# A change to a kernel

A Trainium2 kernel in raw Bass. Each change is traced through the code before it is run; then its result is given, and at the end why.

## The inputs

From the reference program:

~~~python
kernel_name = 'mk_adj_preln_d2_adj_r2_5f3689'
~~~

The reference program's inputs, by name, type and shape:

~~~text
x: float32 [4096, 128]
adj: float32 [4096, 4096]
L0_gnn_weight: float32 [128, 128]
L0_gnn_bias: float32 [128]
L1_gnn_context: float32 [4096, 256]
L1_gnn_W_common: float32 [128, 256]
L1_gnn_w_left: float32 [128]
L1_gnn_b_left: float32 []
L1_gnn_w_right: float32 [128]
L1_gnn_b_right: float32 []
~~~

## The kernel

This version passes the check below. Parts that the changes do not touch are left out, as marked.

~~~python
import math
from contextlib import ExitStack
import concourse.bass as bass
from concourse import mybir
F32 = mybir.dt.float32
F16 = mybir.dt.float16
BF16 = mybir.dt.bfloat16
I8 = mybir.dt.int8
ALU = mybir.AluOpType
ACT = mybir.ActivationFunctionType
AX_X = mybir.AxisListType.X
RMAX = bass.bass_isa.ReduceOp.max
P = 128
Q = 32
NQ = P // Q
L = 4
CH = L * P
XSLOTS = 4
HB = 2
HALVES = L // HB
TSLOTS = 4
XT_AHEAD = 4
BESIDE = 8
LOW, HIGH = range(NQ // 2), range(NQ // 2, NQ)
MIN_NORM2 = 1e-30
MAX_NORM = 1.0 - 1e-5
ARTANH_RIM = 6.103033822758835
ARTANH_CLIP = 1.0 - 1e-7
LN_EPS = 1e-5
SLOPE = 0.2
SCALE = 4096.0
class Steps:
    def __init__(self, eng, sem, base=0):
        self.eng, self.sem, self.base, self.n = eng, sem, base, 0
    def __call__(self, ins):
        self.n += 1
        ins.then_inc(self.sem, 1)
        self.eng.wait_ge(self.sem, self.base + self.n)
def bass_two_graph_layers(nc, x, adj, weight, bias, context, w_common, w_left, b_left, w_right, b_right, out):
    N, D = x.shape
    C = context.shape[1]
    NK = N // P
    NC = N // CH
    TH = NC * HALVES
    GW = 2 * D + 2
    assert D == P and NC % 2 == 0 and NC >= 4 and w_common.shape == (P, C)
    with ExitStack() as ctx:
        def sb(name, shape, dt):
            return ctx.enter_context(nc.sbuf_tensor(name, shape, dt))
        def sem(name):
            return ctx.enter_context(nc.semaphore(name))
        mask = sb("mask", [P, NC, NK, CH], I8)
        h2_room = sb("h2_room", [P, NK * D * 4], I8)
        XT_BYTES = NK * D * 4
        phase_1_bytes = XT_BYTES + XSLOTS * CH * L * 4 + TSLOTS * CH * 4
        phase_2_bytes = 2 * NK * GW * 2 + 3 * 2 * L * CH * 2
        room = sb("room", [P, max(phase_1_bytes, phase_2_bytes) + CH * 4], I8)
# ... lines 58 to 69 left out
        def view(tensor, offset, shape, dt):
            size = {F32: 4, F16: 2, BF16: 2}[dt]
            n = 1
            for s in shape:
                n *= s
            v = tensor[:, offset:offset + n * size].bitcast(dt)
            if len(shape) == 2:
                v = v.rearrange("p (a b) -> p a b", a=shape[0])
            if len(shape) == 3:
                v = v.rearrange("p (a b c) -> p a b c", a=shape[0], b=shape[1])
            return v
        o = 0
        xt = view(room, o, [NK, D], F32)
        o += NK * D * 4
        loaded = view(room, o, [XSLOTS, L * NQ, L * Q], F32)
        o += XSLOTS * CH * L * 4
        turned = view(room, o, [TSLOTS, CH], F32)
        o = room.shape[1] - CH * 4
        support_T = view(room, o, [CH], F32)
        half_slot = L * CH * 2
        nl_at = XT_BYTES
        assert nl_at == 4 * half_slot and (NC - XSLOTS) % XSLOTS == 0
        nl_even = view(room, nl_at, [CH], F32)
        o = nl_at + CH * 4
        G = [None, None]
# ... lines 95 to 113 left out
        def tmp(shape):
            n = 4
            for d in shape:
                n *= d
            place[0] -= n
            assert place[0] >= NK * CH
            return view(scratch, place[0], shape, F32)
# ... lines 121 to 129 left out
        ps = ctx.enter_context(nc.psum_tensor("ps", [P, 8, 512], F32))
# ... lines 131 to 135 left out
        nl_dram = nc.dram_tensor("neg_left", (NK, P), F32, kind="Internal").ap()
        weights_in, context_weights_in = sem("weights_in"), sem("context_weights_in")
        x_in_sem, cx_in = [sem(f"x_loaded_{l}") for l in range(L)], [sem(f"context_loaded_{l}") for l in range(L)]
        zeroed, ident_made, powers_made = sem("ident_zeroed"), sem("ident_made"), sem("powers_made")
        adj_in = [sem(f"adj_loaded_{s}") for s in range(XSLOTS)]
        block_turned, block_multiplied, half_signed = sem("block_turned"), sem("block_multiplied"), sem("half_signed")
        dve_step, pool_step, weight_heads, weights_summed = (sem("dve_step"), sem("pool_step"), sem("weight_heads"),
                                                            sem("weights_summed"))
# ... lines 144 to 152 left out
        tangent_scales, fb_ready, xt_ready = sem("tangent_scales"), sem("fb_ready"), sem("xt_ready")
# ... lines 154 to 173 left out
        def nodes(t):
            return t.rearrange("(s b l q) d -> s b q l d", b=NQ, l=L, q=Q)
        x_n, out_n = nodes(x), nodes(out)
        x_l, cx_l = (t.rearrange("(s b l q) d -> l b q s d", b=NQ, l=L, q=Q) for t in (x, context))
        adj_n = adj.rearrange("(s r p) (g b j) -> s g b p r j", r=CH // Q, p=Q, b=NQ, j=L * Q)
        def pick(view_, c):
            if isinstance(c, int):
                return view_[c]
            v = view_[bass.ds(c, 1)]
            names = "abdefg"[:len(v.shape) - 1]
            return v.rearrange(f"z {' '.join(names)} -> (z {names[0]}) {' '.join(names[1:])}")
        def chunked(eng, chunk):
            chunk(0, 0)
            chunk(1, 1)
            with eng.Fori(1, NC // 2) as pair:
                chunk(pair * 2, 0)
                chunk(pair * 2 + 1, 1)
        def cols(t, start, n):
            return t[:, start:start + n] if isinstance(start, int) else t[:, bass.ds(start, n)]
        def nl_count(c, parity):
            if isinstance(c, int):
                return 16 * (c // 2 + 1)
            return c * 8 + (8 if parity else 16)
        def slot(c, g):
            return g % 3 if isinstance(c, int) and c == 0 else (3, 4, 0, 1)[g % 4]
        def compared_by_dve(c, g):
            return L if isinstance(c, int) and c == 0 and g == 0 else HB
        def by_l(t, l, j=None):
            v = t.rearrange("p (s l) d -> p l s d", l=L)[:, l]
            return v if j is None else v[:, j * L:(j + 1) * L]
        def cols_l(t, l, j=None):
            v = t.rearrange("p (s l) -> p l s", l=L)[:, l]
            return v if j is None else v[:, j * L:(j + 1) * L]
        groups = [(u // 2, u % 2, [L * s + u // 2 for s in range(L * (u % 2), L * (u % 2) + L)])
                  for u in range(NK // L)]
        NG = len(groups)
# ... lines 210 to 212 left out
        def _(sp):
            def load_nodes(t, src, into, blocks):
                for l in range(L):
                    for b in blocks:
                        sp.dma_start(by_l(t, l)[b * Q:(b + 1) * Q], src[l, b]).then_inc(into[l], 16)
            load_nodes(x_in, x_l, x_in_sem, LOW)
            def store_x1(p):
                sp.wait_ge(x1_ready, p + 1)
                os = pick(out_n, p)
                for b in range(NQ):
                    sp.dma_start(os[b], xk[b * Q:(b + 1) * Q]).then_inc(x1_stored, 16)
            def load_x(p):
                if not (isinstance(p, int) and p == 0):
                    sp.wait_ge(x1_stored, p * (16 * NQ))
                    sp.wait_ge(h2_ready, p)
                xs = pick(x_n, p)
                for b in range(NQ):
                    sp.dma_start(xk[b * Q:(b + 1) * Q], xs[b]).then_inc(xk_loaded, 16)
            def load(c, _):
                rows = pick(adj_n, c)
                for g in range(NC):
                    if not (isinstance(c, int) and c == 0 and g < XSLOTS):
                        sp.wait_ge(block_turned, c * NK + L * (g - XSLOTS + 1))
                    for b in LOW:
                        sp.dma_start(loaded[b * Q:(b + 1) * Q, g % XSLOTS], rows[g, b]).then_inc(
                            adj_in[g % XSLOTS], 16)
                    if isinstance(c, int) and c == 0 and g == XSLOTS - 1:
                        load_nodes(cx, cx_l, cx_in, range(NQ))
                    if g == 1 and not (isinstance(c, int) and c < 2):
                        store_x1(c - 2)
                    if g == 3 and not (isinstance(c, int) and c < 1):
                        load_x(c - 1)
            def neg_left_row(c, parity):
                sp.dma_start(nl[parity], (nl_dram[c * L:(c + 1) * L] if isinstance(c, int) else
                                          nl_dram[bass.ds(c * L, L)]).rearrange("(a l) p -> a (l p)", a=1)
                             .broadcast_to([P, CH])).then_inc(nl_loaded[parity], 16)
            chunked(sp, load)
            sp.wait_ge(nl_stored, 16)
            sp.wait_ge(block_turned, NC * NK - (XSLOTS - 1) * L)
            neg_left_row(0, 0)
            store_x1(NC - 2)
            load_x(NC - 1)
            def rows_out(p):
                os = pick(out_n, p)
                for b in range(NQ):
                    sp.dma_start(x1k[b * Q:(b + 1) * Q], os[b]).then_inc(x1_loaded, 16)
                sp.wait_ge(y_ready, p + 1)
                for b in range(NQ):
                    sp.dma_start(os[b], y[b * Q:(b + 1) * Q]).then_inc(out_stored, 16)
            def chunk_of_phase_2(c, parity):
                sp.wait_ge(parts_ready, c * NC - NC)
                neg_left_row(c, parity)
                rows_out(c - 2)
            store_x1(NC - 1)
            neg_left_row(1, 1)
            sp.wait_ge(x1_stored, NC * 16 * NQ)
            sp.wait_ge(rest_ready, NK)
            sp.wait_ge(rest0_ready, NC)
# ... lines 271 to 273 left out
            rows_out(NC - 2)
            for b in range(NQ):
                sp.dma_start(x1k[b * Q:(b + 1) * Q], out_n[NC - 1, b]).then_inc(x1_loaded, 16)
            for l in range(0, L, 2):
                sp.wait_ge(y_ready, NC + l // 2)
                for b in range(NQ):
                    sp.dma_start(out_n[NC - 1, b][:, l:l + 2], y[b * Q:(b + 1) * Q, l:l + 2]).then_inc(out_stored, 16)
            sp.wait_ge(out_stored, (NC + 1) * 16 * NQ)
        @block.gpsimd
        def _(pool):
# ... lines 284 to 299 left out
            def power(dst, src, exponent):
                n = src.shape[1]
                return nc.gpsimd.tensor_tensor(dst, src, exponent.broadcast_to([P, n]), ALU.pow)
            def square_h(u):
                l, j, ks = groups[u]
                pool.wait_ge(h_ready, L * (u + 1))
                nc.gpsimd.tensor_tensor(by_l(x_in, l, j), by_l(h, l, j), by_l(h, l, j), ALU.mult).then_inc(h_squared, 1)
            for l in range(L):
# ... lines 308 to 313 left out
                if 0 < l < L - 1:
                    square_h(l - 1)
            for u in range(NG + 1):
                if L - 2 <= u < NG:
                    square_h(u)
                if u >= 2 and u % 2 == 0:
# ... lines 320 to 327 left out
            def left_or_right(w, part):
                ks = slice(part * BESIDE, (part + 1) * BESIDE)
                if w == 0 and part == 0:
                    pool.wait_ge(v_copied, 1)
                    pool.wait_ge(roots_asked, 1)
                    for l in range(L):
                        pool.wait_ge(cx_in[l], 16 * NQ)
                side(nc.gpsimd.tensor_tensor(products, cx[:, ks, :],
                                             v_rows[:, w, :].unsqueeze(1).broadcast_to([P, BESIDE, C]), ALU.mult))
# ... lines 337 to 341 left out
            def sums_and_rows():
                side(tt(r_col[:], lr[:, 1, :], wlr[:, 3:4].broadcast_to([P, NK]), ALU.add))
                side(tt(lr[:, 0, :], lr[:, 0, :], wlr[:, 2:3].broadcast_to([P, NK]), ALU.add))
                side(tt(neg_l, constants[:, 2:3].broadcast_to([P, NK]), lr[:, 0, :], ALU.subtract))
                pool.dma_start(nl_dram.rearrange("k p -> p k"), neg_l, allow_slow_non_contiguous=True).then_inc(
                    nl_stored, 16)
            def largest():
                for k in range(1, NK):
                    so_far = r_col[:, 0:1] if k == 1 else extreme[:, k % 2:k % 2 + 1]
                    side(nc.gpsimd.tensor_scalar(extreme[:, 1 - k % 2:2 - k % 2], r_col[:, k:k + 1], so_far, None,
                                                 ALU.max))
                nc.gpsimd.partition_all_reduce(extreme[:, 2:3], extreme[:, NK % 2:NK % 2 + 1], P, RMAX).then_inc(
                    rmax_all, 1)
                pool.wait_ge(rmax_all, 1)
            def exponents():
                R = extreme[:, 2:3].broadcast_to([P, NK])
                pool.wait_ge(nl_stored, 16)
                side(tt(a_col, lr[:, 0, :], R, ALU.add))
                side(tt(s1_col, r_col[:], R, ALU.subtract))
                side(tt(b_col, a_col, constants[:, 0:1].broadcast_to([P, NK]), ALU.mult))
                side(tt(s0_col, s1_col, constants[:, 0:1].broadcast_to([P, NK]), ALU.mult))
                nc.gpsimd.tensor_scalar(lr[:, 0, :], a_col, 0.0, None, ALU.max)
                side(nc.gpsimd.tensor_scalar(extreme, a_col, 0.0, SLOPE, ALU.min, ALU.mult))
                side(tt(lr[:, 0, :], lr[:, 0, :], extreme, ALU.add))
                side(tt(a_col, a_col, lr[:, 0, :], ALU.subtract))
                side(tt(b_col, b_col, lr[:, 0, :], ALU.subtract))
            def exponentials(n):
                two = factors[:, 2 * n:2 * n + 2, :].rearrange("p a k -> p (a k)")
                side(nc.gpsimd.tensor_tensor(two, euler[:].broadcast_to([P, 2 * NK]), two, ALU.pow))
                if n == 1:
                    nc.gpsimd.tensor_tensor(two, two, constants[:, 1:2].broadcast_to([P, 2 * NK]), ALU.mult).then_inc(
                        factors_ready, 1)
# ... lines 374 to 376 left out
            def beside(n=1):
                for _ in range(n):
                    if parts:
                        f, args = parts.pop(0)
                        f(*args)
            pool.wait_ge(xt_ready, NK)
            beside()
            def norms(p):
                pool.wait_ge(sums_ready, p + 1)
                nc.gpsimd.tensor_tensor(post[:, 8:16], post[:, 0:8], powers[:], ALU.pow).then_inc(norms_ready, 1)
            def inverse_std(p):
                pool.wait_ge(var_ready, p + 1)
                nc.gpsimd.tensor_tensor(post[:, 48:52], post[:, 40:44], powers[:, 0:L], ALU.pow).then_inc(std_ready, 1)
# ... lines 390 to 414 left out
            def last_steps(c, parity):
                step = Steps(pool, pool_step, c)
                pool.wait_ge(recip_ready, c + 1)
                if not (isinstance(c, int) and c == 0):
                    pool.wait_ge(out_stored, c * (16 * NQ))
                step(nc.gpsimd.tensor_tensor(y, summed[:, :, 0:D], summed[:, :, D:2 * D], ALU.add))
                ins = nc.gpsimd.tensor_tensor(y, y, post[:, 52:52 + L].unsqueeze(2).broadcast_to([P, L, D]), ALU.mult)
                ins.then_inc(summed_read, 1)
                pool.wait_ge(y_relu, c + 1)
                pool.wait_ge(x1_loaded, c * (16 * NQ) + 16 * NQ)
                nc.gpsimd.tensor_tensor(y, y, x1k, ALU.add).then_inc(y_ready, 1)
            last_steps(0, 0)
# ... lines 427 to 432 left out
        def _(pe):
# ... lines 434 to 437 left out
            pe.matmul(ps_W[:, P:P + 1], W_in, hb_colv, start=True, stop=True).then_inc(small_turned, 1)
            for u in range(NG + 1):
                if u < NG:
                    pe.wait_ge(h_ready, L * (u + 1))
                    if u >= 2:
# ... lines 443 to 461 left out
            def turn_support(p):
                pe.wait_ge(support_copied, p + 1)
                if not (isinstance(p, int) and p == 0):
                    pe.wait_ge(relu_ready, p)
                    pe.wait_ge(u_squared, p)
                for l in range(L):
                    mm = pe.transpose(support[:, l, :], support_T[:, l * P:(l + 1) * P], ident[:])
                mm.then_inc(support_turned, 1)
            def product(c, parity):
                number = isinstance(c, int)
                if not number or c >= 2:
                    pe.wait_ge(support_copied, c - 1)
                for k in range(NK):
                    pe.wait_ge(block_turned, c * NK + k + 1)
                    if number and c == 0:
                        pe.wait_ge(xt_ready, k + 1)
                    pe.matmul(acc[parity], xt[:, k, :], turned[:, k % TSLOTS, :],
                              start=(k == 0), stop=(k == NK - 1)).then_inc(block_multiplied, 1)
                    if k == 2 and not (number and c == 0):
                        turn_support(c - 1)
            chunked(pe, product)
            turn_support(NC - 1)
            def attend(c, parity):
                number = isinstance(c, int)
                for g in range(NC):
                    pe.wait_ge(parts_ready, c * NC + g + 1)
                    for t in range(L):
                        if g == 0 and not (number and c == 0):
                            pe.wait_ge(rows_taken, c * L + t - L + 1)
                        if g == 0 and number and c == 0:
                            if t == 0:
                                pe.wait_ge(weight_cols, 1)
                            if t == 2:
                                pe.wait_ge(sums_ready, NC)
                        for kk in range(L):
                            k = g * L + kk
                            if number and c == 0 and t == 0:
                                pe.wait_ge(rest_ready, k + 1)
                                pe.wait_ge(rest0_ready, g + 1)
# ... lines 501 to 509 left out
        def _(act):
# ... lines 511 to 513 left out
            def load_high(rows, g):
                for b in HIGH:
                    act.dma_start(loaded[b * Q:(b + 1) * Q, g % XSLOTS], rows[g, b]).then_inc(adj_in[g % XSLOTS], 16)
            for l in range(L):
                for b in HIGH:
                    act.dma_start(by_l(x_in, l)[b * Q:(b + 1) * Q], x_l[l, b]).then_inc(x_in_sem[l], 16)
            for g in range(XSLOTS):
                load_high(adj_n[0], g)
            def copy_hT(u):
                act.wait_ge(hT_turned, u + 1)
                if u >= 2:
                    act.wait_ge(mx_done, u - 1)
                nc.scalar.activation(hT[:, u % 2, :], ps_hT[u % 2], ACT.Copy).then_inc(hT_copied, 1)
            def copy_mx(u):
                l, j, ks = groups[u]
                act.wait_ge(mx_done, u + 1)
                nc.scalar.activation(by_l(mx, l, j).rearrange("p (n a) d -> p n a d", a=2), ps_mx[u % 2],
                                     ACT.Copy).then_inc(mx_copied, 1)
            for u, (l, j, ks) in enumerate(groups):
                act.wait_ge(affine_ready, l + 1)
                for k in ks:
                    nc.scalar.activation(h[:, k, :], x_in[:, k, :], ACT.Relu, bias=sv[:, 3, k:k + 1],
                                         scale=sv[:, 2, k:k + 1]).then_inc(h_ready, 1)
                if u == 0:
                    act.wait_ge(bias_powers, 1)
                    nc.scalar.activation(post[:, 2:3], post[:, 1:2], ACT.Tanh).then_inc(bias_tanh, 1)
                if u == 1:
                    act.wait_ge(small_turned, 2)
                    nc.scalar.activation(WT, ps_W, ACT.Copy).then_inc(wt_copied, 1)
                if u >= 1:
                    copy_hT(u - 1)
                if u >= 2:
                    copy_mx(u - 2)
            copy_hT(NG - 1)
            copy_mx(NG - 2)
            copy_mx(NG - 1)
            act.wait_ge(powers_made, 1)
            for n, (asked, count, fn, row, rows, done) in enumerate((
                    (roots_asked, 1, ACT.Sqrt, 5, 2, roots_done), (act_asked, 1, ACT.Ln, 8, 2, act_done),
                    (act_asked, 2, ACT.Tanh, 11, 1, act_done), (roots_asked, 2, ACT.Sqrt, 5, 1, roots_done),
                    (act_asked, 3, ACT.Ln, 8, 2, act_done))):
                nc.scalar.activation(table_cells[:, n:n + 1], powers[:, L:L + 1], fn)
                act.wait_ge(asked, count)
                nc.scalar.activation(sv[:, row:row + rows, :], sv[:, row:row + rows, :], fn).then_inc(done, 1)
                if n == 0:
                    act.wait_ge(v_made, 1)
                    nc.scalar.activation(v_rows.rearrange("p a b -> p (a b)"), ps_v, ACT.Copy).then_inc(v_copied, 1)
            def bias_part(k):
                if k >= XT_AHEAD:
                    act.wait_ge(xt_ready, k - XT_AHEAD + 1)
                nc.scalar.activation(fb[:, k % XT_AHEAD, :], hb, ACT.Copy, scale=sv[:, 14, k:k + 1]).then_inc(
                    fb_ready, 1)
            act.wait_ge(tangent_scales, 1)
            for k in range(XT_AHEAD):
                bias_part(k)
            def post_steps(p):
                row = p * L
                def copy():
                    act.wait_ge(block_multiplied, p * NK + NK)
                    if not (isinstance(p, int) and p == 0):
                        act.wait_ge(support_turned, p)
                    nc.scalar.activation(support_T[:], acc_of[0], ACT.Copy).then_inc(support_copied, 1)
                def squares():
                    act.wait_ge(relu_ready, p + 1)
                    nc.scalar.activation(sq1, support, ACT.Square).then_inc(u_squared, 1)
                    nc.scalar.activation(sq2, relu_u[:], ACT.Square).then_inc(relu_squared, 1)
                def tanh():
                    act.wait_ge(shrunk_ready, p + 1)
                    nc.scalar.activation(post[:, 28:32], post[:, 24:28], ACT.Tanh).then_inc(tanh_ready, 1)
                def normed():
                    act.wait_ge(norm2_ready, p + 1)
                    if isinstance(p, int) and p == NC - 1:
                        act.wait_ge(rest0_ready, 1)
                    for l in range(L):
                        dst = (h2[:, row + l, :] if isinstance(p, int) else
                               h2[:, bass.ds(row + l, 1), :].rearrange("p o d -> p (o d)"))
                        ins = nc.scalar.activation(dst, xk[:, l, :], ACT.Relu, bias=post[:, 36 + l:37 + l],
                                                   scale=post[:, 48 + l:49 + l])
                    ins.then_inc(h2_ready, 1)
                return {0: copy, 4: squares, 8: tanh, 15: normed}
            acc_of = [None]
            def signs(c, parity):
                number = isinstance(c, int)
                acc_of[0] = acc[1 - parity]
                steps = {} if number and c == 0 else post_steps(c - 1)
                mc = mask[:, c] if number else mask[:, bass.ds(c, 1)].rearrange("p o k i -> p (o k) i")
                rows = pick(adj_n, c)
                further = None if number and c == NC - 1 else adj_n[c + 1] if number else pick(adj_n, c + 1)
                for half in range(TH):
                    act.wait_ge(block_turned, c * NK + HB * (half + 1))
                    slots = half % HALVES * HB
                    nc.scalar.activation(mc[:, half * HB:(half + 1) * HB, :], turned[:, slots:slots + HB, :],
                                         ACT.Sign).then_inc(half_signed, 1)
                    if number and c == 0:
                        for k in range(XT_AHEAD + half * HB, min(NK, XT_AHEAD + (half + 1) * HB)):
                            bias_part(k)
                    if half in steps:
                        steps[half]()
                    if half % HALVES == HALVES - 1:
                        tile = half // HALVES + XSLOTS
                        if tile < NC:
                            load_high(rows, tile)
                        elif further is not None:
                            load_high(further, tile - NC)
            for c in range(NC):
                signs(c, c % 2)
            acc_of[0] = acc[1]
            last = post_steps(NC - 1)
            last[0]()
            act.wait_ge(half_signed, NC * TH)
            def heads(g):
                act.wait_ge(h2_ready, g + 1)
                for k in range(g * L, g * L + L):
                    nc.scalar.activation(G[1][:, k, 0:D], h2[:, k, :], ACT.Copy,
                                         scale=s1_col[:, k:k + 1]).then_inc(head_ready, 1)
            def edges(c, parity):
                number = isinstance(c, int)
                mc = mask[:, c] if number else mask[:, bass.ds(c, 1)].rearrange("p o k i -> p (o k) i")
                for g in range(NC):
                    if number and c == 0 and g:
                        heads(g)
                    if number and c == 0:
                        if g >= 3:
                            act.wait_ge(parts_used, g - 2)
                    elif number and c == 1 and g < 2:
                        act.wait_ge(edges_ready, NC)
                    elif g == 3:
                        act.wait_ge(rows_summed, c * L)
                    else:
                        act.wait_ge(parts_used, c * (NC - 1) + g - 3 if g > 3 else
                                    c * (NC - 1) - (NC - 1) + g + 5)
                    nc.scalar.activation(neg[slot(c, g)], mc[:, g * L:(g + 1) * L, :], ACT.Relu,
                                         scale=4.0).then_inc(edges_ready, 1)
                    if g == (1 if number else 2) and not (number and c == 0):
                        scale_rows(c - 1)
                    if g == 0:
                        act.wait_ge(nl_loaded[parity], nl_count(c, parity))
                    ins = None
                    for kk in range(compared_by_dve(c, g), L):
                        k = g * L + kk
                        ins = nc.scalar.activation(pos[slot(c, g)][:, kk, :], nl[parity], ACT.Sign, scale=-1.0,
                                                   bias=r_col[:, k:k + 1])
                    if ins is not None:
                        ins.then_inc(signs_ready, 1)
                    if number and c == 0 and g == 0:
                        heads(g)
                        last[4]()
                    if number and c == 0 and g in (2, 6):
                        last[8 if g == 2 else 15]()
                    if g == NC // 2 and not (number and c == 0):
                        relu_rows(c - 1)
            def relu_rows(p):
                act.wait_ge(summed_read, p + 1)
                nc.scalar.activation(y, y, ACT.Relu).then_inc(y_relu, 1)
            def scale_rows(p):
                for t in range(L):
                    act.wait_ge(rows_summed, p * L + t + 1)
                    if not (isinstance(p, int) and p == 0 and t < 2):
                        act.wait_ge(rows_taken, p * L + t - 1)
                    nc.scalar.activation(neg_part[:, t % 2, :], ps[:, 2 * t, 0:GW], ACT.Copy,
                                         scale=cols(b_col, p * L + t, 1)).then_inc(neg_scaled, 1)
            chunked(act, edges)
            scale_rows(NC - 1)
        @block.vector
        def _(dve):
            v = nc.vector
            step = Steps(dve, dve_step)
            def affine0(l):
                dve.wait_ge(rstd0_ready, l + 1)
                v.scalar_tensor_tensor(out=cols_l(sv[:, 3, :], l), in0=by_l(mv0, l)[:, :, 0], scalar=-1.0,
                                       in1=cols_l(sv[:, 2, :], l), op0=ALU.mult, op1=ALU.mult).then_inc(
                    affine_ready, 1)
            for l in range(L):
                dve.wait_ge(x_in_sem[l], 16 * NQ)
                ks = range(l, NK, L)
                for k in ks:
                    ins = v.bn_stats(stats0[:, k, :], x_in[:, k, :])
                if l >= 1:
                    affine0(l - 1)
                step(ins)
                for k in ks:
                    ins = v.bn_aggr(mv0[:, k, :], stats0[:, k, :])
                step(ins)
                v.tensor_scalar(cols_l(sv[:, 0, :], l), by_l(mv0, l)[:, :, 1], LN_EPS, None, ALU.add).then_inc(
                    var0_ready, 1)
                if l == 1:
                    dve.wait_ge(bias_tanh, 1)
                    step(v.scalar_tensor_tensor(out=post[:, 4:5], in0=post[:, 2:3], scalar=MAX_NORM,
                                                in1=post[:, 3:4], op0=ALU.min, op1=ALU.mult))
                    v.tensor_scalar(hb_colv, b_colv, post[:, 4:5], None, ALU.mult).then_inc(bias_ready, 1)
                if l == 0:
                    dve.wait_ge(weights_in, 16 * 3)
                    step(v.tensor_tensor(b_sq, bias_b, bias_b, ALU.mult))
                    step(v.reduce_sum(post[:, 0:1], b_sq, AX_X))
                    v.tensor_scalar(post[:, 0:1], post[:, 0:1], MIN_NORM2, None, ALU.max).then_inc(bias_summed, 1)
            affine0(L - 1)
            step(v.tensor_scalar(hb, bias_b, post[:, 4:5], None, ALU.mult))
            step(v.tensor_tensor(b_sq, hb, hb, ALU.mult))
            step(v.reduce_sum(post[:, 5:6], b_sq, AX_X))
            b2 = post[:, 5:6]
            def turn_block(c, k):
                g, l = k // L, k % L
                if l == 0:
                    dve.wait_ge(adj_in[g % XSLOTS], c * (16 * NQ * NC // XSLOTS) + 16 * NQ * (g // XSLOTS + 1))
                if not (isinstance(c, int) and c == 0 and k < TSLOTS):
                    dve.wait_ge(block_multiplied, c * NK + k - TSLOTS + 1)
                    if k % HB == 0:
                        dve.wait_ge(half_signed, c * TH + (k - TSLOTS) // HB + 1)
                v.transpose(
                    turned[:, k % TSLOTS, :].rearrange("p (l b i) -> p b l i", l=L, b=NQ),
                    loaded[:, g % XSLOTS, :, l * Q:(l + 1) * Q].rearrange("p (b l) q -> p b l q", b=NQ)).then_inc(
                    block_turned, 1)
            for u in range(NG + 2):
                if u < NG:
                    l, j, ks = groups[u]
                    dve.wait_ge(h_squared, u + 1)
                    v.reduce_sum(cols_l(sv[:, 5, :], l, j), by_l(x_in, l, j), AX_X)
                if NG - TSLOTS <= u < NG:
                    turn_block(0, u - (NG - TSLOTS))
                if u >= 2:
                    l, j, ks = groups[u - 2]
                    if u % 2 == 0:
                        dve.wait_ge(mx_squared, u // 2)
                    else:
                        dve.wait_ge(mx_copied, u - 1)
                        dve.wait_ge(h_squared, u - 1)
                        got = by_l(mx, l, j)[:, :, 0:D]
                        step(v.tensor_tensor(by_l(h, l, j), got, got, ALU.mult))
                    ins = v.reduce_sum(cols_l(sv[:, 6, :], l, j), by_l(h, l, j), AX_X)
            step(ins)
            HN, MN, P1, X2, T1, T2 = (sv[:, n, :] for n in (5, 6, 10, 12, 13, 14))
            MB = mx[:, :, D]
            def artanh_over(n, inv, dst, cap, asked):
                lo, hi = sv[:, 8, :], sv[:, 9, :]
                p, q, s, m = sv[:, 15, :], sv[:, 20, :], sv[:, 21, :], sv[:, 22, :]
                step(v.tensor_scalar(p, n, cap, None, ALU.min))
                v.tensor_scalar(lo, p, 1.0, None, ALU.add)
                v.tensor_scalar(hi, p, -1.0, 1.0, ALU.mult, ALU.add).then_inc(act_asked, 1)
                step(v.tensor_tensor(q, p, p, ALU.mult))
                step(v.tensor_scalar(s, q, 1.0 / 13, None, ALU.mult))
                for c in (1 / 11, 1 / 9, 1 / 7, 1 / 5, 1 / 3):
                    step(v.scalar_tensor_tensor(out=s, in0=s, scalar=c, in1=q, op0=ALU.add, op1=ALU.mult))
                v.tensor_scalar(m, p, 0.3, None, ALU.is_lt)
                step(v.scalar_tensor_tensor(out=s, in0=s, scalar=1.0, in1=p, op0=ALU.add, op1=ALU.mult))
                dve.wait_ge(act_done, asked)
                step(v.tensor_tensor(lo, lo, hi, ALU.subtract))
                step(v.scalar_tensor_tensor(out=s, in0=lo, scalar=-0.5, in1=s, op0=ALU.mult, op1=ALU.add))
                step(v.tensor_tensor(s, s, m, ALU.mult))
                step(v.scalar_tensor_tensor(out=lo, in0=lo, scalar=0.5, in1=s, op0=ALU.mult, op1=ALU.add))
                step(v.tensor_tensor(dst, lo, inv, ALU.mult))
            v.tensor_scalar(sv[:, 5:7, :], sv[:, 5:7, :], MIN_NORM2, None, ALU.max).then_inc(roots_asked, 1)
            dve.wait_ge(roots_done, 1)
            step(v.reciprocal(sv[:, 24:26, :], sv[:, 5:7, :]))
            artanh_over(HN, sv[:, 24, :], T1, ARTANH_CLIP, 1)
            v.tensor_tensor(sv[:, 11, :], T1, MN, ALU.mult).then_inc(act_asked, 1)
            dve.wait_ge(act_done, 2)
            step(v.tensor_scalar(P1, sv[:, 11, :], MAX_NORM, None, ALU.min))
            step(v.tensor_tensor(X2, P1, P1, ALU.mult))
            step(v.tensor_tensor(P1, P1, sv[:, 25, :], ALU.mult))
            XY = sv[:, 16, :]
            step(v.tensor_tensor(XY, P1, MB, ALU.mult))
            step(v.tensor_scalar(XY, XY, 2.0, 1.0, ALU.mult, ALU.add))
            A, B, DEN = sv[:, 17, :], sv[:, 18, :], sv[:, 19, :]
            v.tensor_scalar(A, XY, b2, None, ALU.add)
            v.tensor_scalar(B, X2, -1.0, 1.0, ALU.mult, ALU.add)
            step(v.scalar_tensor_tensor(out=DEN, in0=X2, scalar=b2, in1=XY, op0=ALU.mult, op1=ALU.add))
            step(v.tensor_scalar(DEN, DEN, 1e-15, None, ALU.max))
            step(v.reciprocal(DEN, DEN))
            v.tensor_tensor(B, B, DEN, ALU.mult)
            step(v.tensor_tensor(A, A, P1, ALU.mult))
            step(v.tensor_tensor(A, A, DEN, ALU.mult))
            step(v.tensor_tensor(T1, MN, A, ALU.mult))
            step(v.tensor_tensor(T1, T1, T1, ALU.mult))
            step(v.tensor_tensor(T2, A, B, ALU.mult))
            step(v.tensor_tensor(T2, T2, MB, ALU.mult))
            step(v.scalar_tensor_tensor(out=T1, in0=T2, scalar=2.0, in1=T1, op0=ALU.mult, op1=ALU.add))
            step(v.tensor_tensor(T2, B, B, ALU.mult))
            step(v.scalar_tensor_tensor(out=HN, in0=T2, scalar=b2, in1=T1, op0=ALU.mult, op1=ALU.add))
            v.tensor_scalar(HN, HN, MIN_NORM2, None, ALU.max).then_inc(roots_asked, 1)
            dve.wait_ge(roots_done, 2)
            step(v.reciprocal(sv[:, 24, :], HN))
            artanh_over(HN, sv[:, 24, :], T1, MAX_NORM, 3)
            v.tensor_tensor(T2, B, T1, ALU.mult)
            v.tensor_tensor(T1, A, T1, ALU.mult).then_inc(tangent_scales, 1)
            dve.wait_ge(tangent_scales, 1)
            def tangent(k):
                dve.wait_ge(fb_ready, k + 1)
                v.scalar_tensor_tensor(out=xt[:, k, :], in0=mx[:, k, 0:D], scalar=T1[:, k:k + 1],
                                       in1=fb[:, k % XT_AHEAD, :], op0=ALU.mult, op1=ALU.add).then_inc(xt_ready, 1)
            POST = 6
            def post_steps(p):
                first = isinstance(p, int) and p == 0
                chain = Steps(dve, dve_step, p * POST + step.n)
                UI, RN, INV, F, VN, TH_, TF, CO = (post[:, a:b] for a, b in (
                    (8, 12), (12, 16), (16, 20), (20, 24), (24, 28), (28, 32), (32, 36), (56, 60)))
                def relu():
                    dve.wait_ge(support_turned, p + 1)
                    v.tensor_scalar(relu_u[:], support, 0.0, None, ALU.max).then_inc(relu_ready, 1)
                def sums_u():
                    dve.wait_ge(u_squared, p + 1)
                    v.reduce_sum(post[:, 0:4], sq1, AX_X)
                def sums_relu():
                    dve.wait_ge(relu_squared, p + 1)
                    chain(v.reduce_sum(post[:, 4:8], sq2, AX_X))
                    v.tensor_scalar(post[:, 0:8], post[:, 0:8], MIN_NORM2, None, ALU.max).then_inc(sums_ready, 1)
                def shrink():
                    dve.wait_ge(norms_ready, p + 1)
                    chain(v.tensor_scalar(F, UI, ARTANH_RIM, 1.0, ALU.mult, ALU.min))
                    v.tensor_tensor(VN, F, RN, ALU.mult).then_inc(shrunk_ready, 1)
                def coefficient():
                    dve.wait_ge(tanh_ready, p + 1)
                    v.reciprocal(INV, VN)
                    chain(v.scalar_tensor_tensor(out=TF, in0=TH_, scalar=MAX_NORM, in1=F, op0=ALU.min, op1=ALU.mult))
                    chain(v.tensor_tensor(CO, TF, INV, ALU.mult))
                def residual(ls):
                    if ls[0] == 0:
                        dve.wait_ge(xk_loaded, p * (16 * NQ) + 16 * NQ)
                    for l in ls:
                        ins = v.scalar_tensor_tensor(out=xk[:, l, :], in0=relu_u[:, l, :], scalar=CO[:, l:l + 1],
                                                     in1=xk[:, l, :], op0=ALU.mult, op1=ALU.add)
                    if ls[-1] == L - 1:
                        ins.then_inc(x1_ready, 1)
                def spread(ls):
                    if ls[0] == 0:
                        dve.wait_ge(x1_ready, p + 1)
                    for l in ls:
                        ins = v.bn_stats(stats[:, l, :], xk[:, l, :])
                    if ls[-1] == L - 1:
                        chain(ins)
                def variance():
                    v.memset(post[:, 61:62], 0.0)
                    for l in range(L):
                        ins = v.bn_aggr(mv[:, l, :], stats[:, l, :])
                    chain(ins)
                    v.tensor_scalar(post[:, 40:44], mv[:, :, 1], LN_EPS, None, ALU.add).then_inc(var_ready, 1)
                def affine():
                    dve.wait_ge(std_ready, p + 1)
                    if not first:
                        dve.wait_ge(h2_ready, p)
                    v.scalar_tensor_tensor(out=post[:, 36:40], in0=mv[:, :, 0], scalar=-1.0, in1=post[:, 48:52],
                                           op0=ALU.mult, op1=ALU.mult).then_inc(norm2_ready, 1)
                return {7: relu, 12: sums_u, 13: sums_relu, 17: shrink, 20: coefficient,
                        21: lambda: residual((0, 1)), 22: lambda: residual((2, 3)), 23: lambda: spread((0, 1)),
                        24: lambda: spread((2, 3)), 25: variance, 29: affine}
            def turn(c, parity):
                number = isinstance(c, int)
                steps = {} if number and c == 0 else post_steps(c - 1)
                for k in range(NK):
                    if not (number and c == 0 and k < TSLOTS):
                        turn_block(c, k)
                    if number and c == 0:
                        tangent(k)
                    if k in steps:
                        steps[k]()
            chunked(dve, turn)
            last = [f for _, f in sorted(post_steps(NC - 1).items())]
            def compare(c, parity, g):
                if isinstance(c, int) and c == 0 and g == 0:
                    dve.wait_ge(block_multiplied, (NC - 1) * NK + NK // 2)
                    dve.wait_ge(nl_loaded[0], 16)
                else:
                    dve.wait_ge(edges_ready, c * NC + g + 1)
                for kk in range(compared_by_dve(c, g)):
                    k = g * L + kk
                    ins = v.tensor_scalar(pos[slot(c, g)][:, kk, :], nl[parity], r_col[:, k:k + 1], -1.0,
                                          ALU.is_le, ALU.add)
                ins.then_inc(compared, 1)
            compare(0, 0, 0)
            dve.wait_ge(block_multiplied, NC * NK)
            dve.wait_ge(half_signed, NC * TH)
            dve.wait_ge(factors_ready, 1)
            for w, s_col in ((0, s0_col), (1, s1_col)):
                ins = v.tensor_copy(G[w][:, :, 2 * D], s_col[:])
            ins.then_inc(weight_heads, 1)
            dve.wait_ge(weight_heads, 1)
            for w, s_col in ((0, s0_col), (1, s1_col)):
                ins = v.tensor_tensor(G[w][:, :, 2 * D + 1], s_col[:], G[w][:, :, 2 * D], ALU.subtract)
            ins.then_inc(weight_cols, 1)
            last.pop(0)()
            def rests(g, part):
                first = g * L + part * HB if g else 0
                for k in range(first, g * L + (part + 1) * HB) if g or part else ():
                    dve.wait_ge(head_ready, k + 1)
                    v.scalar_tensor_tensor(out=G[1][:, k, D:2 * D], in0=h2[:, k, :], scalar=s1_col[:, k:k + 1],
                                           in1=G[1][:, k, 0:D], op0=ALU.mult, op1=ALU.subtract).then_inc(
                        rest_ready, 1)
            def split(c, parity):
                number = isinstance(c, int)
                if not (number and c == 0):
                    dve.wait_ge(nl_loaded[parity], nl_count(c, parity))
                ahead = not (number and c == 0)
                if ahead:
                    compare(c, parity, 0)
                for g in range(NC):
                    pos_g, neg_g = pos[slot(c, g)], neg[slot(c, g)]
                    if not ahead and g:
                        compare(c, parity, g)
                    if not ahead:
                        rests(g, 0)
                    dve.wait_ge(edges_ready, c * NC + g + 1)
                    if ahead or g:
                        dve.wait_ge(signs_ready, c * NC + g)
                    dve.wait_ge(compared, c * NC + g + 1)
                    v.tensor_tensor(pos_g, pos_g, neg_g, ALU.add).then_inc(coded, 1)
                    if not ahead:
                        rests(g, 1)
                    rows_at = 0 if number and c == 1 else 1
                    if ahead and g + 1 < NC and not rows_at <= g <= 1:
                        compare(c, parity, g + 1)
                    dve.wait_ge(coded, c * NC + g + 1)
                    v.tensor_scalar(neg_g, pos_g, 3.0, None, ALU.is_equal)
                    v.tensor_scalar(pos_g, pos_g, 4.0, None, ALU.is_ge).then_inc(parts_ready, 1)
                    if not ahead:
                        for _ in range({0: 2, 1: 1, 2: 3, 3: 3, 4: 1}.get(g, 0)):
                            last.pop(0)()
                    if g == rows_at and ahead:
                        take_rows(c - 1)
                    if ahead and g <= 1 and g >= rows_at:
                        compare(c, parity, g + 1)
            def take(p, t):
                if t == 0 and not (isinstance(p, int) and p == 0):
                    dve.wait_ge(summed_read, p)
                dve.wait_ge(neg_scaled, p * L + t + 1)
                v.scalar_tensor_tensor(out=summed[:, t, :], in0=ps[:, 2 * t + 1, 0:GW],
                                       scalar=cols(a_col, p * L + t, 1), in1=neg_part[:, t % 2, :],
                                       op0=ALU.mult, op1=ALU.add).then_inc(rows_taken, 1)
            def take_rows(p):
                for t in range(L):
                    take(p, t)
                dve.wait_ge(rows_taken, p * L + L)
                v.tensor_tensor(post[:, 56:60], summed[:, :, 2 * D], summed[:, :, 2 * D + 1], ALU.add).then_inc(
                    weights_summed, 1)
                dve.wait_ge(weights_summed, p + 1)
                v.reciprocal(post[:, 52:56], post[:, 56:60]).then_inc(recip_ready, 1)
            chunked(dve, split)
            final = Steps(dve, final_step)
            for l in range(0, L, 2):
                take(NC - 1, l)
                take(NC - 1, l + 1)
                if l == 0:
                    dve.wait_ge(out_stored, (NC - 1) * (16 * NQ))
                two = slice(l, l + 2)
                dve.wait_ge(rows_taken, (NC - 1) * L + l + 2)
                v.tensor_tensor(post[:, 56 + l:58 + l], summed[:, two, 2 * D], summed[:, two, 2 * D + 1], ALU.add)
                final(v.tensor_tensor(y[:, two], summed[:, two, 0:D], summed[:, two, D:2 * D], ALU.add))
                final(v.reciprocal(post[:, 52 + l:54 + l], post[:, 56 + l:58 + l]))
                for n in (l, l + 1):
                    ins = v.tensor_scalar(y[:, n], y[:, n], post[:, 52 + n:53 + n], 0.0, ALU.mult, ALU.max)
                final(ins)
                dve.wait_ge(x1_loaded, NC * (16 * NQ))
                v.tensor_tensor(y[:, two], y[:, two], x1k[:, two], ALU.add).then_inc(y_ready, 1)
_INS = ['x', 'adj', 'L0_gnn_weight', 'L0_gnn_bias', 'L1_gnn_context', 'L1_gnn_W_common', 'L1_gnn_w_left',
        'L1_gnn_b_left', 'L1_gnn_w_right', 'L1_gnn_b_right']
_OUTS = [((4096, 128), 'float32')]
def kernel(**inputs):
    import numpy as _np
    import concourse.bacc as _bacc
    from concourse import mybir as _mybir
    from concourse.bass_utils import run_bass_kernel_spmd as _run
    nc = _bacc.Bacc("TRN2", target_bir_lowering=False, num_devices=1)
    arrays, args = {}, []
    for name in _INS:
        a = _np.ascontiguousarray(inputs[name])
        if a.ndim == 0 or name.endswith(("b_left", "b_right")):
            a = a.reshape(1, 1)
        arrays[f"in_{name}_dram"] = a
        args.append(nc.dram_tensor(f"in_{name}_dram", a.shape, _mybir.dt.from_np(a.dtype), kind="ExternalInput").ap())
    for i, (shape, dtype) in enumerate(_OUTS):
        dt = _mybir.dt.from_np(_np.dtype(dtype))
        args.append(nc.dram_tensor(f"out_{i}_dram", shape, dt, kind="ExternalOutput").ap())
    bass_two_graph_layers(nc, *args)
    r = _run(nc, [arrays], core_ids=[0])
    return r.results[0]["out_0_dram"]
~~~

## The check

Each version is built for the chip and then run in the instruction-level simulator with its race detector on. The run must end, and the outputs must be finite and agree with the reference within bounds. A version can fail by a data race, a semaphore race, a deadlock, NaN or inf, wrong values, a read of memory that it has not written, or a refusal by the build. The simulator fills memory that was never written with NaN and refuses most reads of bytes that still belong to an earlier tile. The race detector takes semaphore waits and drains, with what follows from them, as order. Queue order serves between TensorE's matmuls and transposes, except in the row-tile case below; on another engine it does not order a compute instruction's write after an earlier compute instruction's read, whatever the distance. It also counts as data races, when nothing orders them, two engines on one PSUM bank and 32-partition quadrant, reads included; two matmuls from different row tiles of one tiling mode into one bank and quadrant; and two Pool instructions in which different Q7 cores both read or both write the same 16 partitions, the cores being counted from each operand's start partition. A wait on an engine's compute instruction covers its earlier compute instructions. Most reads of SBUF or PSUM bytes last written under another tensor's name are refused, padding included.

## Change 1, to the kernel above

~~~diff
--- before.py
+++ after.py
@@ -711,25 +711,24 @@
             step(v.tensor_tensor(b_sq, hb, hb, ALU.mult))
             step(v.reduce_sum(post[:, 5:6], b_sq, AX_X))
             b2 = post[:, 5:6]
-            def turn_block(c, k):
+            def turn_pair(c, k):
                 g, l = k // L, k % L
                 if l == 0:
                     dve.wait_ge(adj_in[g % XSLOTS], c * (16 * NQ * NC // XSLOTS) + 16 * NQ * (g // XSLOTS + 1))
                 if not (isinstance(c, int) and c == 0 and k < TSLOTS):
-                    dve.wait_ge(block_multiplied, c * NK + k - TSLOTS + 1)
-                    if k % HB == 0:
-                        dve.wait_ge(half_signed, c * TH + (k - TSLOTS) // HB + 1)
+                    dve.wait_ge(block_multiplied, c * NK + k - TSLOTS + HB)
+                    dve.wait_ge(half_signed, c * TH + (k - TSLOTS) // HB + 1)
                 v.transpose(
-                    turned[:, k % TSLOTS, :].rearrange("p (l b i) -> p b l i", l=L, b=NQ),
-                    loaded[:, g % XSLOTS, :, l * Q:(l + 1) * Q].rearrange("p (b l) q -> p b l q", b=NQ)).then_inc(
-                    block_turned, 1)
+                    turned[:, k % TSLOTS:k % TSLOTS + HB, :].rearrange("p k (l b i) -> p k b l i", l=L, b=NQ),
+                    loaded[:, g % XSLOTS, :, l * Q:(l + HB) * Q].rearrange("p (b l) (k q) -> p k b l q", b=NQ,
+                                                                           k=HB)).then_inc(block_turned, HB)
             for u in range(NG + 2):
                 if u < NG:
                     l, j, ks = groups[u]
                     dve.wait_ge(h_squared, u + 1)
                     v.reduce_sum(cols_l(sv[:, 5, :], l, j), by_l(x_in, l, j), AX_X)
-                if NG - TSLOTS <= u < NG:
-                    turn_block(0, u - (NG - TSLOTS))
+                if NG - TSLOTS <= u < NG and u % HB == 0:
+                    turn_pair(0, u - (NG - TSLOTS))
                 if u >= 2:
                     l, j, ks = groups[u - 2]
                     if u % 2 == 0:
@@ -859,8 +858,8 @@
                 number = isinstance(c, int)
                 steps = {} if number and c == 0 else post_steps(c - 1)
                 for k in range(NK):
-                    if not (number and c == 0 and k < TSLOTS):
-                        turn_block(c, k)
+                    if k % HB == 0 and not (number and c == 0 and k < TSLOTS):
+                        turn_pair(c, k)
                     if number and c == 0:
                         tangent(k)
                     if k in steps:
~~~

### Trace

1. The diff, hunk by hunk.
- `turn_block` becomes `turn_pair`: one `v.transpose` fills two slots of `turned` from 64 columns of one `loaded` slot. Its `block_multiplied` wait gets `+ HB` in place of `+ 1`, the `half_signed` wait is no longer conditional, and `block_turned` rises by HB = 2.
- The prologue over `u` calls it only for even `u`.
- `turn` calls it only for even `k`.
- No buffer, PSUM bank, semaphore or name is added, apart from the function's own name.

2. Sizes. The output is 4096 by 128, so N = 4096, NK = 32, CH = 512, NC = 8, TH = 16, NG = 8. Nothing grows, so no space sum is needed.

3. Are the new views in bounds and equal in shape? k is even, so `k % TSLOTS` is 0 or 2 and the slice is 0:2 or 2:4 of 4 slots. `l` is 0 or 2, so the columns are 0:64 or 64:128 of 128. The output `"p k (l b i) -> p k b l i"` gives [128, 2, 4, 4, 32] with free steps 512, 32, 128, 1. The input `"p (b l) (k q) -> p k b l q"` gives [128, 2, 4, 4, 32] with free steps 32, 512, 128, 1. The shapes agree and both stay inside their views.

4. Are the values the same? The old call for block k read `loaded[..., b, l', 32*l + q]` into `turned[k]` at l'*128 + b*32 + i. In the new call the outer index kk adds 32 to the source column, which is block l + kk, and one slot to the destination. The VectorE transpose works on 32 by 32 blocks, as the Trainium skill's VectorE page says. The innermost run is still 32 on both sides and the partitions still span 128, so each block is an old block, and each lands at its old place. k = 0 and k = 2 together cover blocks 0 to 3.

5. Is an operand with four free dims legal? The output steps 512, 32, 128, 1 do not merge, so it needs four; the input needs three, since b (512) over l (128) merges. The Trainium skill's SBUF page describes an operand as a start address and step/count pairs in a 4-D layout, with the partitions counted separately by `num_active_channels`. Partition plus four free dims fits that. The three-pattern tensor_tensor layout is limited to 3-D, but this instruction has one source and one destination. The skill does not give the transpose's own layout, so a small doubt remains. The largest step, 512, is far from the 16-bit limit. Both operands are fp32 in SBUF and start on partition 0.

6. Is `then_inc(block_turned, HB)` usable? The increment is 2 on an engine instruction. The skill's constraint list says that compute semaphores go by 1, which reads as the usual step; whether the builder refuses another value is not stated. It is a second small doubt. The final count is 8 * 16 * 2 = 256 = NC * NK, as before, so every later threshold keeps its meaning.

7. Who waits on `block_turned`?
- PE waits on `c * NK + k + 1`. For k = 0 the value goes 0 to 2 and passes with block 0 written; k = 1 needs 2 and passes at once with block 1 written by the same instruction. The increment comes on completion, so both slots are complete.
- ACT waits on `c * NK + HB * (half + 1)`: 2, 4, 6, always even.
- SP waits on `c * NK + L * (g - XSLOTS + 1)` and on NC * NK - 12 = 244: multiples of 4.
- Only VectorE increments it, in order, so no wait can be met by a different increment.

8. Does the transpose overwrite a slot still in use? For c = 0, k = 4 it writes slots 0 and 1, and waits on `block_multiplied` >= 4 - 4 + 2 = 2, the matmuls of blocks 0 and 1. It waits on `half_signed` >= 0 + 0 + 1 = 1, the sign of blocks 0 and 1. At k = 30: `block_multiplied` >= 28 and `half_signed` >= 14, which cover blocks 26 and 27 in slots 2 and 3. For c = 1, k = 0: 32 - 2 = 30, and 16 + (-4)//2 + 1 = 15, covering blocks 28 and 29. At k = 2: 32 and 16, covering 30 and 31. Both readers of both slots are covered each time; dropping `if k % HB == 0` loses nothing since k is always even.

9. Is the source ready? At l = 0 the `adj_in` wait is unchanged, and it covers the whole tile, so the pair with l = 2 follows it on the same engine. The tile is refilled only after four more counts of `block_turned`, from SP for LOW partitions and from ACT after the odd half for HIGH. Both thresholds are reached only after the second pair of that tile has completed.

10. Can the earlier, wider wait lock up? In c = 0, `turn_pair(0, 4)` needs matmuls 0 and 1, which need `xt_ready` 2; `tangent(0)` to `tangent(3)` are already issued. `tangent(4)` needs `bias_part(4)`, issued by ACT after the sign of half 0, which needs only count 2, and `bias_part(4)` needs `xt_ready` 1. At k = 8, `half_signed` 3 comes after `bias_part(7)`, which needs `xt_ready` 4. All closed by earlier VectorE work.

11. Middle chunks. At k = 6 the wait is c*32 + 4, so matmul 3, which follows `turn_support(c - 1)`. That needs `support_copied` from ACT's half 0, which needs count c*32 + 2 and the previous chunk's matmuls; k = 0's pair supplies the former. The `relu` step at k = 7 comes later. Pair 12 needs half 4 signed (5), before ACT's `squares`. Pair 20 needs 9, signed ahead of ACT's `tanh`, which needs the step at k = 17. Step 29 precedes the `normed` of half 15, which waits on count 32 from pair 30; that pair needs only half 13. No cycle appears.

12. Prologue. For u = 4 and u = 6 the calls are k = 0 and k = 2; c = 0 and k < TSLOTS skip the reuse waits. Slots 1 and 3 are now written one `u` earlier, at the place where slots 0 and 2 were already written. Some of the early-phase layout is left out; no printed line shows another user of `turned` there.

13. Weighing. Values, slot reuse, source lifetime and progress all close on printed lines. The riskiest access is the two-slot write into `turned`, closed by `dve.wait_ge(block_multiplied, c * NK + k - TSLOTS + HB)` and the `half_signed` wait after it. What remains is a refusal by the build over four free dims or an increment of 2, neither supported strongly. The forecast is a pass.

Verdict before the run: it passes the check (chance of passing: 82 in 100).

### Result

The version passed the check. It also gave the right result on a Trainium2 chip.

## Why change 1 passed

A near version failed with a data race:

~~~text
RaceCondition: Single-core race (core 0)
WRITE(room) without proper synchronization with prior op READ(room) which is PE instruction #70, but this WRITE is only synchronized with PE instructions through #69.
Prior Instruction I-1123 :  PE Matmult wait:S[xt_ready]>=2 out=[dt.float32@ps_set:[[4096, 128], [1, 512]]] in=[dt.float32@room_set+12800:[[14912, 128], [1, 512]], dt.float32@room_set+128:[[14912, 128], [1, 128]]] start_tensor_calc=False stop_tensor_calc=False tile_size=(128, 128) tile_position=(0, 0)  update:S[block_multiplied]++1
[cut]
~~~

From that version to this one (the hunks that bear on the fault; 2 others are left out):

~~~diff
--- before.py
+++ after.py
@@ -712,17 +712,15 @@
             step(v.reduce_sum(post[:, 5:6], b_sq, AX_X))
             b2 = post[:, 5:6]
-            def turn_block(c, k):
+            def turn_pair(c, k):
                 g, l = k // L, k % L
                 if l == 0:
                     dve.wait_ge(adj_in[g % XSLOTS], c * (16 * NQ * NC // XSLOTS) + 16 * NQ * (g // XSLOTS + 1))
                 if not (isinstance(c, int) and c == 0 and k < TSLOTS):
-                    dve.wait_ge(block_multiplied, c * NK + k - TSLOTS + 1)
-                    if k % HB == 0:
-                        dve.wait_ge(half_signed, c * TH + (k - TSLOTS) // HB + 1)
-                if k % 2 == 0:
-                    v.transpose(
-                    turned[:, k % TSLOTS:k%TSLOTS+2, :].rearrange("p k (l b i) -> p k b l i", l=L, b=NQ),
-                    loaded[:, g % XSLOTS, :, l * Q:(l + 2) * Q].rearrange("p (b l) (k q) -> p k b l q", b=NQ, k=2)).then_inc(
-                    block_turned, 1)
+                    dve.wait_ge(block_multiplied, c * NK + k - TSLOTS + HB)
+                    dve.wait_ge(half_signed, c * TH + (k - TSLOTS) // HB + 1)
+                v.transpose(
+                    turned[:, k % TSLOTS:k % TSLOTS + HB, :].rearrange("p k (l b i) -> p k b l i", l=L, b=NQ),
+                    loaded[:, g % XSLOTS, :, l * Q:(l + HB) * Q].rearrange("p (b l) (k q) -> p k b l q", b=NQ,
+                                                                           k=HB)).then_inc(block_turned, HB)
             for u in range(NG + 2):
                 if u < NG:
~~~

The easiest place to break is slot reuse. One `v.transpose` now overwrites two slots of `turned`, while TensorE and ScalarE may still read the blocks held there. `dve.wait_ge(block_multiplied, c * NK + k - TSLOTS + HB)` closes the TensorE side: at c = 0, k = 4 it asks for 2, the matmuls of blocks 0 and 1. The `half_signed` wait after it asks for 1, the sign of the same two blocks.

The near version kept `+ 1` there, so its pair at k = 4 waited for 1 and covered matmul 0 only. The message agrees: the write is synchronized through PE #69, while the read is by PE #70. That matmul carries `wait:S[xt_ready]>=2` and reads `room_set+12800`; `turned` starts at 49152 bytes, or 12288 floats, so 12800 is slot 1, block 1. The rule, from the check's description and the message, is that a write must be ordered after an earlier read by another engine.

The near version also left the increment at 1 per pair. `block_turned` would then reach only 128, and PE's wait for block 4 would need pair k = 8, which itself waits for 5 matmuls. That would likely hang; not run. `then_inc(block_turned, HB)` keeps the total at 256.

The trace in hindsight. The forecast was right. Step 8 decided it: the thresholds 2 and 1 at k = 4, 28 and 14 at k = 30, and 30 and 15 at c = 1, k = 0 each cover both readers of both slots. Step 7 rightly tied the increment of 2 to the unchanged counts. The build and the run settle the doubts of steps 5 and 6: four free dims on the transpose and an increment of 2 were accepted, and the chip result was right too. Step 12 rested partly on left-out layout lines.

To carry over. When one instruction takes over the work of two and writes two ring slots, check that its reuse wait covers the last reader of the second slot, and that its increment still counts both blocks.
